# A change to a kernel

A Trainium2 kernel in raw Bass. Each change is traced through the code before it is run; then its result is given, and at the end why.

## The inputs

From the reference program:

~~~python
kernel_name = 'mk_sandwich_d1_jaxref_r4_8ac30d'
~~~

The reference program's inputs, by name, type and shape:

~~~text
L0_attn_x: float32 [4, 512, 512]
L0_attn_Wq: float32 [16, 32, 32]
L0_attn_Wdkv: float32 [16, 128, 32]
L0_attn_Wuk: float32 [16, 128, 32]
L0_attn_Wuv: float32 [16, 128, 32]
L0_attn_ln_g: float32 [16, 128]
L0_attn_ln_b: float32 [16, 128]
L0_attn_Wo_h: float32 [16, 32, 32]
L0_attn_Wo: float32 [512, 512]
L0_attn_bo: float32 [512]
L0_ffn_w_gate: int8 [512, 2048]
L0_ffn_w_up: int8 [512, 2048]
L0_ffn_w_down: int8 [2048, 512]
L0_ffn_s_gate: float32 [2048]
L0_ffn_s_up: float32 [2048]
L0_ffn_s_down: float32 [512]
~~~

## The kernel

This version passes the check below. Parts that the changes do not touch are left out, as marked.

~~~python
import math
from contextlib import ExitStack
import concourse.bass as bass
from concourse import mybir
P = 128
BATCH, SEQ, EMB = 4, 512, 512
HEADS, HD, LAT = 16, 32, 128
INTER = 2048
TOKENS = BATCH * SEQ
TILES = TOKENS // P
SEQ_TILES = SEQ // P
UNITS = BATCH * HEADS
GROUPS = EMB // P
GH = P // HD
ITILES = INTER // P
CHUNK = 512
CTILES = CHUNK // P
STACK = 3 * HD
EPS = 1e-5
QUADS = BATCH * GROUPS
# ... lines 21 to 36 stand in the diff
    if isinstance(value, int) and value <= 0:
        return
    eng.wait_ge(sem, value)
def wait_apart(eng, sem, value, tally):
# ... lines 41 to 49 left out
A_UNITS = [((a,), 3) for a in range(GH)] + [((a,), 2) for a in range(GH)] + [((0, 1), 1), ((2, 3), 1),
# ... lines 51 to 53 left out
B_AT, C_AT, EVAC_AT = 17, ((0, 23), (1, 30), (3, 30), (2, 30)), 32
# ... lines 55 to 57 left out
LEAD = 8
EARLY_LOW = 7
WARM = 8
MIX_AT = [113 + 11 * t for t in range(7)] + [186, 190, 193, 196, 199, 205, 209, 213, 217]
# ... lines 62 to 67 stand in the diff
def projection(slot, stages):
    step, at = divmod(slot + LEAD * ASLOTS, ASLOTS)
    for when, lag, fn in stages:
        if when == at and 0 <= step - lag < TILES:
# ... lines 72 to 74 left out
def mixing(slot, stages):
    for at, fn in stages:
        for t in range(TILES):
            if slot == MIX_AT[t] + (at if t < 7 else (at + 1) // 2):
                fn(t)
def feeding(slot, stages):
    for at, fn in stages:
        i, rest = divmod(slot - FEED_AT - at, 2)
        if rest == 0 and 0 <= i < ITILES:
            fn(i, i, i % 2)
def due(slot, at):
    n, rest = divmod(slot - at, ASLOTS)
    return n if rest == 0 and 0 <= n < QUADS else None
def block_kernel(nc, x, Wq, Wdkv, Wuk, Wuv, ln_g, ln_b, Wo_h, Wo, bo, w_gate, w_up, w_down,
                 s_gate, s_up, s_down, out):
    f32, f16, bf16 = mybir.dt.float32, mybir.dt.float16, mybir.dt.bfloat16
    ALU, ACT, AX = mybir.AluOpType, mybir.ActivationFunctionType, mybir.AxisListType
    ctx = ExitStack()
    with ctx:
        def sb(name, shape, dt):
            return ctx.enter_context(nc.sbuf_tensor(name, shape, dt))
        def sem(name):
            return ctx.enter_context(nc.semaphore(name))
        ident = sb("ident", [P, P], f32)
# ... lines 99 to 101 left out
        ones = sb("ones", [P, P], f32)
        halfneg = sb("halfneg", [P, 1], f32)
        vec = sb("vec", [P, 4 * HEADS], f32)
        sgate = sb("sgate", [P, ITILES], f32)
        sup = sb("sup", [P, ITILES], f32)
        kscale = sb("kscale", [P, 5], f32)
        keybiasT = sb("keybiasT", [P, GROUPS], f32)
        small = sb("small", [P, 4, 96], f32)
        scratch = sb("scratch", [P, 64], f32)
        p_nw = sb("p_nw", [P, 8, 2, HEADS], f32)
        rowmax = sb("rowmax", [P, 2, GH, SEQ_TILES], f32)
        NM = sb("NM", [P, 2, 2, GH * SEQ_TILES], f16)
        NMT = sb("NMT", [P, 2, HD], f16)
        Rc = sb("Rc", [P, SEQ // HD], f32)
# ... lines 116 to 127 stand in the diff
        SK = nc.dram_tensor("SK", (QUADS, P, 2, SEQ), f16).ap()
        NMD = nc.dram_tensor("NMD", (2, P, HD), f16).ap()
        def flat(t):
            names = "abcd"[:len(t.shape) - 1]
            return t[(slice(None),) * len(t.shape)].rearrange(f"p {' '.join(names)} -> p ({' '.join(names)})") \
                if len(names) > 1 else t[:, :]
        def carve(t, start, shape, dt=f32):
            n = math.prod(shape)
            words = n if dt == f32 else n // 2
            f = flat(t)
            v = f[:, start:start + words] if t.dtype == f32 else f[:, 2 * start:2 * (start + words)].bitcast(f32)
            v = v if dt == f32 else v.bitcast(dt)
            names = "abcd"[:len(shape)]
            return v.rearrange(f"p ({' '.join(names)}) -> p {' '.join(names)}",
                               **{k: s for k, s in zip(names[1:], shape[1:])}) if len(shape) > 1 else v
        wdkv_sb = carve(REG_P, 0, [EMB])
        wuk_sb = carve(REG_P, 512, [EMB])
        wuv_sb = carve(REG_P, 1024, [EMB])
        bdq = carve(REG_P, 1536, [GROUPS, P])
        bdo = carve(REG_P, 2048, [GROUPS, P])
        wo_nat = carve(REG_P, 2560, [GROUPS, EMB])
        bdqT = carve(REG_P, 4608, [GROUPS, P])
        bdoT = carve(REG_P, 5120, [GROUPS, P])
        wukT = carve(REG_P, 5632, [GROUPS, P])
        wuvT = carve(REG_P, 6144, [GROUPS, P])
# ... lines 153 to 159 stand in the diff
        p_ks = carve(REG_W, 2560, [2, 2, SEQ], f16)
        p_xsT = carve(REG_W, 3584, [2, GROUPS, SEQ])
        p_x = carve(REG_W, 8192, [4, EMB])
        p_ln = carve(REG_W, 10240, [4, EMB])
        prob = carve(REG_P, 0, [2, B_COUNT, 512])
        o_x = carve(REG_W, 8192, [2, EMB])
        o_y = carve(REG_W, 9216, [2, EMB])
# ... lines 167 to 180 stand in the diff
        def bank16(n):
            return PS[:, n, :].bitcast(f16)
        def diagonal(n, rows):
            return PS[rows, n, :].rearrange("p (g c) -> p g c", c=P)[:, :, rows]
        def by_head(ap):
            return ap.rearrange("p (h c) -> p h c", c=HD)
        def q_stack(n):
            return STK[:, n % 3, 0, :, :]
        def k_stack(n):
            return STK[:, n % 3, 1, :, :]
        tally = sem("tally")
        consts_ready = sem("consts_ready")
# ... lines 193 to 200 left out
        setup_pe = sem("setup_pe")
        setup_dve = sem("setup_dve")
        setup_act = sem("setup_act")
# ... lines 204 to 221 left out
        p_xsT_ready = sem("p_xsT_ready")
# ... lines 223 to 241 left out
        c_done = sem("c_done")
        o_copied = sem("o_copied")
        s_T = sem("s_T")
# ... lines 245 to 250 stand in the diff
        o_y_chain = sem("o_y_chain")
        o_y_stats = sem("o_y_stats")
        o_y_rstd = sem("o_y_rstd")
# ... lines 254 to 263 left out
        o_x2T_done = sem("o_x2T_done")
        o_x2T_ready = sem("o_x2T_ready")
# ... lines 266 to 287 left out
        def gram_and_values(t):
            at = 4 if t < PAIRED else 6
# ... lines 290 to 365 left out
        def _(pool):
# ... lines 367 to 380 left out
            def x_low(t):
                pool.wait_ge(p_xhi_ready, t + 1)
                pool.tensor_tensor(p_xs[:, t % 2, :, 1, :], p_xT[:, t % 2, :, :], p_xs[:, t % 2, :, 0, :],
                                   ALU.subtract).then_inc(p_xlo_ready, 1)
            def inverse(t):
                pool.wait_ge(p_var_eps, t + 1)
                wait(pool, p_value_ready, t - 7)
                pool.tensor_tensor(p_nw[:, t % 8, 1, :], p_nw[:, t % 8, 0, :], halfneg[:, :].to_broadcast([P, HEADS]),
                                   ALU.pow).then_inc(p_inverse, 1)
            def scaled_x(t):
                pool.wait_ge(p_inverse, t + 1)
                pool.tensor_tensor(by_head(p_ln[:, t % 4, :]), by_head(p_ln[:, t % 4, :]), across(p_nw[:, t % 8, 1, :]),
                                   ALU.mult).then_inc(p_scaled, 1)
            def value(t):
                pool.wait_ge(p_value_raw, t + 1)
                pool.tensor_tensor(V[:, t, :, :], V[:, t, :, :], across(p_nw[:, t % 8, 1, :]), ALU.mult)\
# ... lines 397 to 405 left out
                    p, blocks = p.rearrange("p (i c) -> p i c", c=P)[:, 0:4:2, :], [[0, 2], [1, P]]
                pool.affine_select(out=p, in_=p, compare_op=ALU.is_ge, fill=0.0, base=0, pattern=blocks,
                                   channel_multiplier=-1).then_inc(b_ready, 1)
# ... lines 409 to 415 stand in the diff
                    for parity in range(2):
                        pool.wait_ge(k_stored[parity], 16 * QUADS // 2)
                        pool.wait_ge(x_stored[parity], 16 * TILES // 2)
                pool.dma_start(w_gu[:, m, k, :], (w_gate, w_up)[m][P * k:P * k + P, :]).then_inc(wgu_in, 16)
            def load_down():
                pool.wait_ge(c_done, QUADS)
                pool.wait_ge(b_done, B_COUNT * QUADS)
# ... lines 423 to 432 left out
            def x2_low(t):
                pool.wait_ge(o_hi_ready, t + 1)
                pool.tensor_tensor(o_parts[:, t % 2, 1, :], o_x2[:, t % 2, :], o_parts[:, t % 2, 0, :],
                                   ALU.subtract).then_inc(o_lo_ready, 1)
            def fused_low(n, i, u):
                pool.wait_ge(fhi_ready, n + (1 + PRIMED))
                pool.tensor_tensor(fused[:, 1, bass.ds(i, 1), :].rearrange("p a t -> p (a t)"), f_prod[:, u, :],
                                   fused[:, 0, bass.ds(i, 1), :].rearrange("p a t -> p (a t)"),
                                   ALU.subtract).then_inc(flo_ready, 1)
            x_scale(0)
            pool.wait_ge(p_rstd, 1)
            for n in range(3):
                wait(pool, stack_ones, n)
# ... lines 446 to 450 left out
            for slot in range(-LEAD * ASLOTS, SLOTS):
                n, k = divmod(slot - B_AT - 1, ASLOTS)
                if 0 <= n < QUADS and k < B_COUNT:
                    causal(n, k)
                projection(slot, [(3, -1, since(EARLY, x_scale)), (4, 2, since(EARLY_LOW, x_low)), (8, 2, inverse),
                                  (9, 2, scaled_x), (3, 6, since(SEQ_TILES, value))])
                if slot in (2, 5, 8, 11):
                    value((slot - 2) // 3)
# ... lines 459 to 464 stand in the diff
                    load_gate_up(GATE_UP_AT.index(slot))
                if slot == FEED_AT + 10:
                    load_down()
            def finish(c):
                for u in range(CTILES):
# ... lines 470 to 472 left out
                    pool.tensor_scalar(st[:, 8:9], st[:, 7:8], EPS, None, ALU.add).then_inc(y_pool, 1)
# ... lines 474 to 477 left out
                    pool.tensor_scalar(st[:, 10:11], st[:, 6:7], st[:, 9:10], -1.0, ALU.mult, ALU.mult)\
# ... lines 479 to 486 left out
        def _(act):
            def ln(t):
# ... lines 489 to 491 left out
                act.activation(p_ln[:, t % 4, :], p_x[:, t % 4, :], ACT.Identity,
                               scale=st[:, 9:10], bias=st[:, 10:11]).then_inc(p_ln_ready, 1)
            def xT(t):
                act.wait_ge(p_T_done, t + 1)
                wait(act, p_N_done, t - 1)
                wait(act, p_xlo_ready, t - 1)
                act.activation(p_xT[:, t % 2, :, :].rearrange("p g c -> p (g c)"), bank(6), ACT.Copy)\
                    .then_inc(p_xT_ready, 1)
            def x_high(t):
# ... lines 501 to 503 left out
                act.activation(p_xs[:, t % 2, :, 0, :], p_xT[:, t % 2, :, :], ACT.Copy).then_inc(p_xhi_ready, 1)
            def value_raw(t):
                act.wait_ge(p_N_done, t + 1)
                act.activation(V[:, t, :, :].rearrange("p (g a) d -> p g (a d)", g=GROUPS), gram_and_values(t)[:, 1, :, :],
                               ACT.Copy).then_inc(p_value_raw, 1)
            def scaled_xT(t):
                b, s = divmod(t, SEQ_TILES)
                act.wait_ge(p_sT_done, t + 1)
                wait(act, p_K_done, GROUPS * (b - 1))
                act.activation(p_xsT[:, b % 2, :, P * s:P * s + P], bank(7).rearrange("p (g c) -> p g c", c=P),
                               ACT.Copy).then_inc(p_xsT_ready, 1)
            def key_high(n):
                act.wait_ge(p_K_done, n + 1)
                if n == 0:
                    act.wait_ge(setup_dve, nth(SETUP_DVE, "keybias"))
                if n >= 2:
                    stored(act, k_stored, n - 2)
                act.activation(p_ks[:, n % 2, 0, :], bank(6), ACT.Identity,
# ... lines 522 to 528 stand in the diff
            def exps(n, k):
                v = B_COUNT * n + k
                act.wait_ge(b_done, v + 1)
                if v == 0:
                    act.wait_ge(setup_dve, nth(SETUP_DVE, "bounds"))
                wait(act, c_done, n - 1)
                act.activation(prob[:, n % 2, k, :], bank(2 + v % 2), ACT.Exp, scale=kscale[:, 2:3])\
# ... lines 536 to 542 stand in the diff
                act.activation(o_y[:, t % 2, :], o_y[:, t % 2, :], ACT.Identity,
                               scale=st[:, 9:10], bias=st[:, 10:11]).then_inc(o_y_ln, 1)
            def x2_high(t):
                act.wait_ge(o_x2_ready, t + 1)
                wait(act, o_x2T_done, t - 1)
                act.activation(o_parts[:, t % 2, 0, :], o_x2[:, t % 2, :], ACT.Copy).then_inc(o_hi_ready, 1)
            def x2_T(t):
                b, s = divmod(t, SEQ_TILES)
                act.wait_ge(o_x2T_done, t + 1)
                act.activation(x2T[:, GROUPS * b:GROUPS * b + GROUPS, s, :, :],
                               bank16(7).rearrange("p (h k c) -> p k h c", h=2, c=P), ACT.Copy).then_inc(o_x2T_ready, 1)
            def silu(n, i, u):
                act.wait_ge(gate_done, n + 1)
                act.wait_ge(fuse_ready, n + 1)
                act.activation(f_silu[:, u, :], bank(u), ACT.Silu, scale=sgate[:, bass.ds(i, 1)]).then_inc(silu_ready, 1)
            def fused_high(n, i, u):
                act.wait_ge(fuse_ready, n + (1 + PRIMED))
                act.activation(fused[:, 0, bass.ds(i, 1), :].rearrange("p a t -> p (a t)"),
                               f_prod[:, u, :], ACT.Copy).then_inc(fhi_ready, 1)
# ... lines 562 to 564 left out
            act.wait_ge(setup_dve, nth(SETUP_DVE, "bdzero"))
# ... lines 566 to 575 left out
            act.wait_ge(setup_pe, nth(SETUP_PE, "G"))
            for a in range(GH):
                rows = slice(HD * a, HD * a + HD)
                last = act.activation(GMN[rows, :, 0, rows], diagonal(4, rows), ACT.Copy, scale=1.0 / LAT)
            last.then_inc(setup_act, 1)
            act.wait_ge(setup_pe, nth(SETUP_PE, "N"))
            for a in range(GH // 2):
                rows = slice(HD * a, HD * a + HD)
                last = act.activation(GMN[rows, :, 2, rows], diagonal(7, rows), ACT.Copy)
            last.then_inc(setup_act, 1)
            x_high(0)
            act.activation(scratch[:, 60:61], ident[:, 0:1], ACT.Exp)
            for primed in (silu_ready, fhi_ready, y_ln):
                act.sem_inc(primed, PRIMED)
            for slot in range(-LEAD * ASLOTS, SLOTS):
                n = due(slot, EVAC_AT)
                if n is not None:
                    copied(n)
                n, k = divmod(slot - B_AT, ASLOTS)
                if 0 <= n < QUADS and k < B_COUNT:
                    exps(n, k)
                projection(slot, [(1, 0, since(1, ln)), (0, 7, key_high), (6, 2, value_raw), (8, 1, since(1, xT)),
                                  (9, 1, since(1, x_high)), (9, 3, scaled_xT)])
                k, rest = divmod(slot - WO_AT - 1, 2)
                if rest == 0 and 0 <= k < GROUPS:
# ... lines 601 to 606 stand in the diff
                feeding(slot, [(1, silu), (3, fused_high)])
            def finish(c):
                for u in range(CTILES):
                    st = small[:, u % 2, 64:]
                    act.wait_ge(y_rstd, c * CTILES + (u + 1))
                    act.activation(f_y[:, u % 2, :], f_y[:, u % 2, :], ACT.Identity,
                                   scale=st[:, 9:10], bias=st[:, 10:11]).then_inc(y_ln, 1)
# ... lines 614 to 623 left out
        def _(dve):
            links = [0]
            def link(ins):
                links[0] += 1
                ins.then_inc(setup_chain, 1)
                dve.wait_ge(setup_chain, links[0])
            def absolute(out, a):
                return dve.scalar_tensor_tensor(out, a, -1.0, a, ALU.mult, ALU.max)
# ... lines 632 to 649 left out
            def x_low(t):
                dve.wait_ge(p_xhi_ready, t + 1)
                dve.tensor_tensor(p_xs[:, t % 2, :, 1, :], bank(6).rearrange("p (g c) -> p g c", c=P),
                                  p_xs[:, t % 2, :, 0, :], ALU.subtract).then_inc(p_xlo_ready, 1)
            g, b = vec[:, 0:HEADS], vec[:, HEADS:2 * HEADS]
            dve.memset(ones[:, :], 1.0).then_inc(setup_dve, 1)
            dve.memset(bdo, 0.0)
            dve.memset(bdq, 0.0).then_inc(setup_dve, 1)
# ... lines 658 to 660 left out
            dve.wait_ge(setup_pe, nth(SETUP_PE, "mean"))
            dve.scalar_tensor_tensor(wc, bank(0), -1.0 / LAT, wdkv_sb, ALU.mult, ALU.add).then_inc(setup_dve, 1)
            x_shift(0)
            def copy_out(name, n, dst):
                dve.wait_ge(setup_pe, nth(SETUP_PE, name))
                dve.tensor_copy(dst, PS[:, n, 0:dst.shape[1]]).then_inc(setup_dve, 1)
# ... lines 667 to 669 left out
            copy_out("vecT", 5, vec[:, :])
            dve.wait_ge(setup_dve, nth(SETUP_DVE, "vecT"))
            absolute(scratch[:, 0:16], g)
            link(absolute(scratch[:, 16:32], b))
            link(dve.scalar_tensor_tensor(scratch[:, 32:48], scratch[:, 0:16], LATENT_MAX, scratch[:, 16:32],
                                          ALU.mult, ALU.add))
# ... lines 676 to 681 stand in the diff
            x_shift(1)
            dve.wait_ge(consts_ready, 10)
            dve.wait_ge(setup_pe, nth(SETUP_PE, "N"))
            for a in range(GH // 2, GH):
                rows = slice(HD * a, HD * a + HD)
                last = dve.tensor_copy(GMN[rows, :, 2, rows], diagonal(7, rows))
            last.then_inc(setup_dve, 1)
            for t in range(2, EARLY):
                statistics(t)
            def product(t):
                dve.wait_ge(p_G_done, t + 1)
                wait(dve, p_var_ready, t)
# ... lines 694 to 696 left out
            def variance(t):
                dve.wait_ge(p_prod_ready, t + 1)
                wait(dve, p_value_ready, t - 7)
                dve.tensor_reduce(p_nw[:, t % 8, 0, :], by_head(p_prod), AX.X, ALU.add).then_inc(p_var_ready, 1)
            def var_eps(t):
                dve.wait_ge(p_var_ready, t + 1)
                a = p_nw[:, t % 8, 0, :]
                dve.tensor_scalar(a, a, 0.0, EPS, ALU.max, ALU.add).then_inc(p_var_eps, 1)
# ... lines 705 to 712 left out
            def leftovers(t):
                if t == 0:
# ... lines 715 to 717 left out
                    dve.tensor_tensor(by_head(gA), by_head(bank(1)), across(g), ALU.mult).then_inc(setup_dve, 1)
                    dve.wait_ge(setup_pe, nth(SETUP_PE, "fuseT"))
                    dve.tensor_reduce(scratch[0:1, 17:18], bank(2)[0:1, 0:P], AX.X, ALU.max).then_inc(setup_dve, 1)
                if t == 1:
                    dve.wait_ge(setup_pe, nth(SETUP_PE, "keybound"))
# ... lines 723 to 725 left out
                    dve.tensor_scalar(kscale[:, 2:3], kscale[:, 0:1], 1.0 / math.sqrt(LAT), None, ALU.mult)\
                        .then_inc(setup_dve, 1)
                    dve.tensor_tensor(by_head(bA), by_head(bank(1)), across(b), ALU.mult).then_inc(setup_dve, 1)
                if t == 2:
                    dve.wait_ge(setup_pe, nth(SETUP_PE, "M"))
                    for a in range(GH):
                        rows = slice(HD * a, HD * a + HD)
                        last = dve.tensor_scalar(GMN[rows, :, 1, rows], diagonal(3, rows), kscale[rows, 1:2], None,
                                                 ALU.mult)
                    last.then_inc(setup_dve, 1)
                    dve.tensor_tensor(by_head(bU), by_head(bank(0)), across(b), ALU.mult).then_inc(setup_dve, 1)
                if t == 3:
                    dve.wait_ge(setup_pe, nth(SETUP_PE, "keybias"))
                    dve.tensor_scalar(keybiasT[:, :], PS[:, 1, 0:GROUPS], kscale[:, 1:2], None, ALU.mult)\
                        .then_inc(setup_dve, 1)
                    dve.wait_ge(setup_pe, nth(SETUP_PE, "fuseall"))
                    dve.tensor_scalar(scratch[:, 18:19], bank(2)[:, 0:1], 1e-30, RAW_BOUND ** 2 / FUSE_BOUND,
                                      ALU.max, ALU.mult).then_inc(setup_dve, 1)
# ... lines 744 to 749 stand in the diff
                    dve.tensor_scalar(sgate[:, :], vec[:, 32:48], 1.0 / X2_SCALE, None, ALU.mult)
# ... lines 751 to 756 stand in the diff
                w = (s + 1) * P
                dve.wait_ge(a_done, u + 1)
                if j == 0:
                    wait(dve, nm_chain, 2 * n - 2)
                dve.tensor_reduce(rowmax[:, n % 2, heads[0]:heads[-1] + 1, s],
                                  PS[:, u % 2, 0:len(heads) * w].rearrange("p (i c) -> p i c", c=w),
                                  AX.X, ALU.max).then_inc(a_read, 1)
            def negmax(n):
                top = rowmax[:, n % 2, :, :].rearrange("p a s -> p (a s)")
                dve.wait_ge(a_read, A_COUNT * (n + 1))
                wait(dve, nm_ready, n - 1)
                dve.tensor_scalar(NM[:, n % 2, 0, :], top, -1.0, None, ALU.mult).then_inc(nm_chain, 1)
                dve.wait_ge(nm_chain, 2 * n + 1)
                dve.scalar_tensor_tensor(NM[:, n % 2, 1, :], top, -1.0, NM[:, n % 2, 0, :],
                                         ALU.mult, ALU.subtract).then_inc(nm_chain, 1)
# ... lines 772 to 776 left out
            def sums_T(n):
                dve.wait_ge(c_done, n + 1)
                wait(dve, s_inverse, n)
                dve.transpose(T1[:, :], bank(5)).then_inc(s_T, 1)
            def sums_inverse(n):
                dve.wait_ge(s_T, n + 1)
                wait(dve, s_spread, n)
                dve.reciprocal(Rc[:, :], T1[:, :].rearrange("p (j c) -> p j c", c=HD)[:, :, 0]).then_inc(s_inverse, 1)
            def sums_spread(n):
                dve.wait_ge(s_inverse, n + 1)
                wait(dve, o_scaled, n)
                dve.transpose(RA[:, :].rearrange("p (j c) -> p j c", c=HD),
                              Rc[:, :].unsqueeze(2).to_broadcast([P, SEQ // HD, HD])).then_inc(s_spread, 1)
            def y(t):
                if t == 0:
# ... lines 792 to 798 stand in the diff
                dve.bn_stats(small[:, t % 4, 16:22], o_y[:, t % 2, :]).then_inc(o_y_chain, 1)
            def y_aggregate(t):
                dve.wait_ge(o_y_chain, 2 * t + 1)
                dve.bn_aggr(small[:, t % 4, 22:24], small[:, t % 4, 16:22]).then_inc(o_y_chain, 1)
            def y_var_eps(t):
                dve.wait_ge(o_y_chain, 2 * t + 2)
                dve.tensor_scalar(small[:, t % 4, 24:25], small[:, t % 4, 23:24], EPS, None, ALU.add)\
                    .then_inc(o_y_stats, 1)
            def y_mean_shift(t):
                st = small[:, t % 4, 16:]
                dve.wait_ge(o_y_rstd, t + 1)
                dve.tensor_scalar(st[:, 10:11], st[:, 6:7], st[:, 9:10], -1.0, ALU.mult, ALU.mult)\
                    .then_inc(o_y_shift, 1)
            def x1_sum(t):
                dve.wait_ge(o_x_in[t % 2], (t // 2 + 1) * 16)
                dve.wait_ge(o_y_ln, t + 1)
                dve.tensor_tensor(x1[:, t, :], o_y[:, t % 2, :], o_x[:, t % 2, :], ALU.add).then_inc(o_x1_raw, 1)
# ... lines 816 to 830 left out
            def x2(t):
                st = small[:, t % 4, 32:]
                dve.wait_ge(o_x1_shift, t + 1)
                wait(dve, o_lo_ready, t - 1)
                if t == 0:
                    dve.wait_ge(p_sT_done, TILES)
                dve.tensor_scalar(o_x2[:, t % 2, :], x1[:, t, :], st[:, 9:10],
                                  st[:, 10:11], ALU.mult, ALU.add).then_inc(o_x2_ready, 1)
            def fuse(n, i, u):
# ... lines 840 to 842 left out
                dve.scalar_tensor_tensor(f_prod[:, u, :], bank(2 + u), sup[:, bass.ds(i, 1)], f_silu[:, u, :],
                                         ALU.mult, ALU.mult).then_inc(fuse_ready, 1)
# ... lines 845 to 847 left out
            for slot in range(-LEAD * ASLOTS, SLOTS):
                n, j = divmod(slot, ASLOTS)
                if 0 <= n < QUADS:
                    maxima(n, j)
                    if j == A_COUNT - 1:
                        negmax(n)
                projection(slot, [(0, 0, since(2, x_shift)), (0, -1, since(EARLY, x_stats)),
                                  (1, -1, since(EARLY, x_aggregate)), (2, -1, since(EARLY, x_var_eps)), (1, 7, key_low), (5, 2, product),
# ... lines 856 to 861 stand in the diff
                        stage(n)
                mixing(slot, [(4, y), (4, y_bn), (4, y_aggregate), (4, y_var_eps), (6, y_mean_shift), (7, x1_sum),
                              (7, x1_bn), (8, x1_aggregate), (8, x1_var_eps), (10, x1_mean_shift), (10, x2)])
                feeding(slot, [(2, fuse)])
            def finish(c):
                def add_residual(u):
                    t = c * CTILES + u
                    dve.wait_ge(y_ln, t + (1 + PRIMED))
                    dve.tensor_tensor(f_out[:, u, :], f_y[:, u % 2, :],
                                      x1[:, bass.ds(t, 1), :].rearrange("p a e -> p (a e)"), ALU.add)\
# ... lines 872 to 894 left out
        def _(pe):
            def transposes(n, src):
                for g in range(GROUPS):
                    last = pe.transpose(PS[:, n, P * g:P * g + P], src(g), ident[:, :])
                last.then_inc(setup_pe, 1)
            def products(n, lhs, rhs):
                for g in range(GROUPS):
                    last = pe.matmul(PS[:, n, P * g:P * g + P], lhs(g), rhs(g), start=True, stop=True)
                last.then_inc(setup_pe, 1)
# ... lines 904 to 907 left out
            def xln_T(t):
                pe.wait_ge(p_ln_ready, t + 1)
                wait(pe, p_xT_ready, t)
                wait(pe, p_xlo_ready, min(t, EARLY_LOW))
                wait(pe, p_klo_ready, t - 5)
                if t > PAIRED:
                    pe.wait_ge(p_prod_ready, t)
                for g in range(GROUPS):
                    last = pe.transpose(PS[:, 6, P * g:P * g + P], p_ln[:, t % 4, P * g:P * g + P], ident[:, :])
                last.then_inc(p_T_done, 1)
            def gram_values(t):
                if t == 0:
                    pe.wait_ge(setup_dve, nth(SETUP_DVE, "N"))
                    pe.wait_ge(setup_act, nth(SETUP_ACT, "N"))
# ... lines 922 to 927 stand in the diff
                for m, done in ((0, p_G_done), (1, p_N_done)):
                    for g in range(GROUPS):
                        last = pe.matmul(gram_and_values(t)[:, m, g, :], p_xT[:, t % 2, g, :], GMN[:, g, 2 * m, :],
                                         start=True, stop=True)
                    last.then_inc(done, 1)
            def scaled_T(t):
                pe.wait_ge(p_scaled, t + 1)
                wait(pe, p_xsT_ready, t)
                if t == 5:
                    pe.wait_ge(setup_act, nth(SETUP_ACT, "woT3"))
                if t == 6:
                    pe.wait_ge(setup_act, nth(SETUP_ACT, "bo"))
                if PAIRED <= t + 1 < TILES:
                    pe.wait_ge(p_value_raw, t + 2)
                for g in range(GROUPS):
                    last = pe.transpose(PS[:, 7, P * g:P * g + P], p_ln[:, t % 4, P * g:P * g + P], ident[:, :])
                last.then_inc(p_sT_done, 1)
            def keys(n):
                b, g = divmod(n, GROUPS)
                if n == 0:
                    pe.wait_ge(setup_dve, nth(SETUP_DVE, "M"))
                pe.wait_ge(p_xsT_ready, SEQ_TILES * (b + 1))
                pe.wait_ge(p_xT_ready, min(n + 6, TILES))
                pe.wait_ge(p_xlo_ready, min(n + 6, EARLY_LOW))
                wait(pe, p_klo_ready, n)
                wait(pe, o_y_raw, n - 11)
                if PAIRED <= n + 4 < TILES:
                    pe.wait_ge(p_prod_ready, n + 5)
                pe.matmul(bank(6), GMN[:, g, 1, :], p_xsT[:, b % 2, g, :], start=True, stop=True).then_inc(p_K_done, 1)
            def leftovers(t):
                if t == 0:
                    pe.wait_ge(setup_dve, nth(SETUP_DVE, "bdqT"))
                    products(1, group_of(wukT), group_of(bdqT))
                    pe.transpose(bank(2)[0:1, 0:P], scratch[:, 16:17], ident[:, :]).then_inc(setup_pe, 1)
                if t == 1:
                    pe.wait_ge(setup_dve, nth(SETUP_DVE, "fusered"))
                    pe.matmul(bank(2), ones[:, :], absA, start=True, stop=True).then_inc(setup_pe, 1)
                    products(3, tile_of(wc), tile_of(gA))
                if t == 2:
                    pe.wait_ge(setup_dve, nth(SETUP_DVE, "bA"))
                    for g in range(GROUPS):
                        last = pe.matmul(PS[:, 1, g:g + 1], tile_of(bA)(g), ones[:, 0:1], start=True, stop=True)
                    last.then_inc(setup_pe, 1)
                    pe.matmul(bank(2)[:, 0:1], ones[0:1, :], scratch[0:1, 17:18], start=True, stop=True)\
                        .then_inc(setup_pe, 1)
# ... lines 973 to 978 stand in the diff
                    pe.wait_ge(p_xsT_ready, 5)
                else:
                    pe.wait_ge(setup_act, nth(SETUP_ACT, f"woT{k - 1}"))
                transposes(7, lambda g: wo_nat[:, g, P * k:P * k + P])
            def output_bias(i):
                if i == 0:
                    pe.wait_ge(p_xsT_ready, 6)
# ... lines 986 to 992 stand in the diff
                u = A_COUNT * n + j
# ... lines 994 to 1000 stand in the diff
                for i, a in enumerate(heads):
                    pe.matmul(PS[:, u % 2, w * i:w * i + w], q_stack(n)[0:STACK, a, P * s:P * s + P],
                              k_stack(n)[0:STACK, a, 0:w], start=(i == 0), stop=False)
# ... lines 1004 to 1006 left out
            def shifted(n, k):
                v = B_COUNT * n + k
                ps = bank(2 + v % 2)
                q, key = q_stack(n), k_stack(n)
                rows = slice(0, STACK + 2)
                if k == 0:
                    pe.wait_ge(nm_in[n % 3], 16 * (n // 3 + 1))
                    pe.wait_ge(stack_ones, 3)
                    pe.wait_ge(setup_dve, nth(SETUP_DVE, "fusebound"))
                wait(pe, b_exp, v - 1)
                if k < 4:
                    last = pe.matmul(ps, key[rows, k, 0:P], q[rows, k, :], start=True, stop=True)
                elif k < 8:
                    a = k - 4
                    pe.matmul(ps[:, 0:384], key[rows, a, P:2 * P], q[rows, a, P:SEQ], start=True, stop=False)
                    last = pe.matmul(ps[:, 384:512], key[rows, a, 3 * P:SEQ], q[rows, a, 3 * P:SEQ],
                                     start=False, stop=True)
                else:
                    for i in range(2):
                        a = 2 * (k - 8) + i
                        last = pe.matmul(ps[:, 256 * i:256 * i + 256], key[rows, a, 2 * P:3 * P],
                                         q[rows, a, 2 * P:SEQ], start=(i == 0), stop=(i == 1))
                last.then_inc(b_done, 1)
            def weighted(n, t):
                b, g = divmod(n, GROUPS)
                pe.wait_ge(b_ready, B_COUNT * n + P_READY[t])
                if t == 0:
                    pe.wait_ge(p_value_ready, SEQ_TILES * (b + 1))
                    pe.wait_ge(p_prod_ready, PAIRED)
                    pe.wait_ge(p_value_raw, PAIRED)
                    wait(pe, o_copied, n)
                    wait(pe, s_T, n)
# ... lines 1039 to 1058 stand in the diff
                pe.wait_ge(o_lo_ready, t + 1)
                wait(pe, o_x2T_ready, t)
                pe.wait_ge(p_xsT_ready, TILES)
                for part in range(2):
                    for k in range(GROUPS):
                        at = P * (part * GROUPS + k)
                        last = pe.transpose(bank16(7)[:, at:at + P], o_parts[:, t % 2, part, P * k:P * k + P],
                                            ident16[:, :])
                last.then_inc(o_x2T_done, 1)
            def hidden(m, n, i, u, c):
                pe.wait_ge((silu_ready, fuse_ready)[m], n + 1)
                for k in range(GROUPS):
                    for part in range(2):
                        last = pe.matmul(bank(2 * m + u).rearrange("p (s t) -> p s t", t=P),
# ... lines 1073 to 1075 left out
                last.then_inc((gate_done, up_done)[m], 1)
            def gate(n, i, u):
                if n == 0:
                    pe.wait_ge(wgu_in, 32 * GROUPS)
                    pe.wait_ge(o_x2T_ready, CTILES)
                    pe.wait_ge(a_read, A_COUNT * QUADS)
                    pe.wait_ge(b_exp, B_COUNT * (QUADS - 1))
# ... lines 1083 to 1087 left out
            def down(c, u):
                pe.wait_ge(y_read, c * CTILES + (u + 1))
                for i in range(ITILES):
                    if u == 0 and i in (0, ITILES - 2, ITILES - 1):
                        pe.wait_ge(flo_ready, c * ITILES + (max(i + 1, ITILES - 2) + PRIMED))
                    for part in range(2):
                        last = pe.matmul(bank(4 + u % 2), fused[:, part, i, P * u:P * u + P],
# ... lines 1095 to 1104 left out
            pe.transpose(PS[:, 5, 0:64], vec_rows[0:64, :], ident[0:64, 0:64]).then_inc(setup_pe, 1)
            pe.wait_ge(wuv_in, 16)
            transposes(2, tile_of(wuv_sb))
            pe.wait_ge(bdo_in, 16 * GH)
            transposes(7, group_of(bdo))
            xln_T(0)
            pe.wait_ge(setup_dve, nth(SETUP_DVE, "Wc"))
            pe.wait_ge(setup_act, nth(SETUP_ACT, "bdoT"))
# ... lines 1113 to 1116 left out
            pe.wait_ge(bdq_in, 16 * GH)
            transposes(3, group_of(bdq))
            pe.wait_ge(setup_dve, nth(SETUP_DVE, "gU"))
            products(7, tile_of(wc), tile_of(gU))
            pe.sem_inc(down_done, 1)
            for slot in range(-LEAD * ASLOTS, SLOTS):
                n, j = divmod(slot, ASLOTS)
                if 0 <= n < QUADS:
                    scores(n, j)
                projection(slot, [(3, 2, gram_values), (7, 1, since(1, xln_T)), (8, 3, scaled_T), (10, 6, keys), (10, 2, leftovers)])
                k, rest = divmod(slot - WO_AT, 2)
                if rest == 0 and 0 <= k < GROUPS:
# ... lines 1129 to 1134 stand in the diff
                for t, at in C_AT:
                    n = due(slot, at)
                    if n is not None:
                        weighted(n, t)
                mixing(slot, [(g, lambda t, g=g: project(t, g)) for g in range(GROUPS)] + [(14, x2_transposes)])
                feeding(slot, [(0, gate), (1, up)])
                u, rest = divmod(slot - DOWN_AT, 2)
                if rest == 0 and 0 <= u < CTILES:
                    if u == 0:
                        pe.wait_ge(wdn_in, 32)
                        pe.wait_ge(o_copied, QUADS)
                        pe.wait_ge(s_T, QUADS)
# ... lines 1147 to 1174 left out
~~~

## The check

Each version is built for the chip and then run in the instruction-level simulator with its race detector on. The run must end, and the outputs must be finite and agree with the reference within bounds. A version can fail by a data race, a semaphore race, a deadlock, NaN or inf, wrong values, a read of memory that it has not written, or a refusal by the build. The simulator fills memory that was never written with NaN and refuses most reads of bytes that still belong to an earlier tile.

## Change 1, to the kernel above

~~~diff
--- before.py
+++ after.py
@@ -21,16 +21,20 @@
 ASLOTS = 11
 X2_SCALE = 2048.0
 KEY_BOUND = 256.0
+VALUE_BOUND = 16384.0
+WO_BOUND = 16384.0
 LATENT_MAX = 11.5
 FUSE_BOUND = 32000.0
 RAW_BOUND = 2.0 ** 16
 NEG = -1e30
 EARLY = 3
 SETUP_PE = ["mean", "vecT", "wuvT", "bdoT", "U", "G", "wukT", "bdqT", "N", "A", "fuseT",
-            "keybound", "M", "keybias", "fuseall", "vb", "woT0", "woT1", "woT2", "woT3", "bo"]
-SETUP_DVE = ["ones", "bdzero", "Wc", "vecT", "gU", "fusemax", "N", "wukT", "bdqT", "absA", "gA", "fusered",
-             "bounds", "bA", "M", "bU", "keybias", "fusebound", "vb"]
-SETUP_ACT = ["wuvT", "bdoT", "G", "N", "woT0", "woT1", "woT2", "woT3", "bo"]
+            "keybound", "M", "keybias", "fuseall", "vb", "valuebound", "woT0", "woT1", "woT2", "woT3", "bo",
+            "wopeakT", "wopeakall"]
+SETUP_DVE = ["ones", "bdzero", "Wc", "vecT", "gU", "absU", "fusemax", "N", "wukT", "bdqT", "absA", "gA", "fusered",
+             "bounds", "bA", "M", "bU", "keybias", "fusebound", "vb", "valuebound", "wopeak", "wopeakred", "woscale",
+             "wolow0", "wolow1", "wolow2", "wolow3"]
+SETUP_ACT = ["wuvT", "bdoT", "G", "N", "woT0", "woT1", "woT2", "woT3", "bo", "wohigh0", "wohigh1", "wohigh2", "wohigh3"]
 def nth(order, name):
     return order.index(name) + 1
 def wait(eng, sem, value):
@@ -62,6 +66,7 @@
 GATE_UP_AT = [163 + 3 * n for n in range(2 * GROUPS)]
 FEED_AT = 191
 WO_AT, BO_AT = 0, 11
+PEAK_AT, PEAK_ROW_AT, PEAK_ALL_AT, SPLIT_AT = 15, 55, 66, 70
 DOWN_AT = FEED_AT + 2 * ITILES
 SLOTS = DOWN_AT + 8
 PAIRED = 8
@@ -116,12 +121,15 @@
         T1 = sb("T1", [P, SEQ], f32)
         RA = sb("RA", [P, SEQ], f32)
         GMN = sb("GMN", [P, GROUPS, 3, P], f32)
-        WoT = sb("WoT", [P, GROUPS, EMB], f32)
+        WoT = sb("WoT", [P, 2, GROUPS, EMB], f16)
+        O32 = sb("O32", [P, SEQ], f32)
+        wsum = sb("wsum", [P, HD], f32)
+        unscale = sb("unscale", [P, 4], f32)
         bo_all = sb("bo_all", [P, EMB], f32)
         sdown = sb("sdown", [P, EMB], f32)
         REG_W = sb("REG_W", [P, 3 * GROUPS * INTER], f16)
         V = sb("V", [P, TILES, HEADS, HD], f32)
-        OT = sb("OT", [P, QUADS, SEQ], f32)
+        OT = sb("OT", [P, QUADS, 2, SEQ], f16)
         STK = sb("STK", [P, 3, 2, GH, SEQ], f16)
         REG_P = sb("REG_P", [P, 2 * B_COUNT * 512], f32)
         SX = nc.dram_tensor("SX", (BATCH, P, 2 * GROUPS, SEQ), f16).ap()
@@ -153,7 +161,8 @@
         wc = carve(REG_P, 6656, [EMB])
         vb_sb = carve(REG_P, 7168, [GROUPS, P])
         vec_rows = carve(REG_P, 7680, [P])
-        gA, bA, absA, gU, bU = (carve(OT, EMB * n, [EMB]) for n in range(5))
+        gA, bA, absA, gU, bU, absU = (carve(OT, EMB * n, [EMB]) for n in range(6))
+        wo_f32 = carve(OT, 12 * EMB, [GROUPS, EMB])
         p_prod = carve(REG_W, 0, [EMB])
         p_xT = carve(REG_W, 512, [2, GROUPS, P])
         p_xs = carve(REG_W, 1536, [2, 2 * GROUPS, P], f16).rearrange("p b (g h) c -> p b g h c", h=2)
@@ -167,14 +176,14 @@
         o_x2 = carve(REG_W, 10240, [2, EMB])
         o_parts = carve(REG_W, 11264, [2, 2, EMB], f16)
         x1 = carve(V, 0, [TILES, EMB])
-        x2T = flat(OT).bitcast(f16).rearrange("p (q s h c) -> p q s h c", s=SEQ_TILES, h=2, c=P)
+        x2T = flat(OT).rearrange("p (q s h c) -> p q s h c", s=SEQ_TILES, h=2, c=P)
         w_gu = REG_W[:, 0:2 * GROUPS * INTER].rearrange("p (m k n) -> p m k n", m=2, k=GROUPS)
         fused = carve(REG_P, 0, [2, ITILES, CHUNK], f16)
         f_silu = carve(STK, 2048, [2, CHUNK])
         f_prod = carve(STK, 0, [2, CHUNK])
         f_y = carve(STK, 1024, [2, EMB])
         w_dn = [carve(t, at, [ITILES // 2, EMB], f16) for t, at in ((REG_P, 8192), (STK, 3072))]
-        f_out = WoT[:, :, :]
+        f_out = carve(WoT, 0, [GROUPS, EMB])
         PS = ctx.enter_context(nc.psum_tensor("PS", [P, 8, 512], f32))
         def bank(n):
             return PS[:, n, :]
@@ -245,6 +254,8 @@
         s_inverse = sem("s_inverse")
         s_spread = sem("s_spread")
         o_scaled = sem("o_scaled")
+        o_high = sem("o_high")
+        o_low = sem("o_low")
         o_x_in = [sem(f"o_x_in{n}") for n in range(2)]
         o_proj_done = sem("o_proj_done")
         o_y_raw = sem("o_y_raw")
@@ -409,7 +420,10 @@
             def scaled(n):
                 pool.wait_ge(o_copied, n + 1)
                 pool.wait_ge(s_spread, n + 1)
-                pool.tensor_tensor(OT[:, n, :], OT[:, n, :], RA[:, :], ALU.mult).then_inc(o_scaled, 1)
+                pool.tensor_tensor(O32[:, :], O32[:, :], RA[:, :], ALU.mult).then_inc(o_scaled, 1)
+            def outputs_low(n):
+                pool.wait_ge(o_high, n + 1)
+                pool.tensor_tensor(OT[:, n, 1, :], O32[:, :], OT[:, n, 0, :], ALU.subtract).then_inc(o_low, 1)
             def load_gate_up(n):
                 m, k = divmod(n, GROUPS)
                 if n == 0:
@@ -459,6 +473,9 @@
                 n = due(slot, EVAC_AT + 3)
                 if n is not None:
                     scaled(n)
+                n = due(slot, EVAC_AT + 5)
+                if n is not None:
+                    outputs_low(n)
                 mixing(slot, [(5, y_scale), (9, x1_scale), (12, x2_low)])
                 feeding(slot, [(4, fused_low)])
                 if slot in GATE_UP_AT:
@@ -522,7 +539,10 @@
                                bias=keybiasT[:, n % GROUPS:n % GROUPS + 1]).then_inc(p_khi_ready, 1)
             def output_weights(k):
                 act.wait_ge(setup_pe, nth(SETUP_PE, f"woT{k}"))
-                act.activation(WoT[:, k, :], bank(7), ACT.Copy).then_inc(setup_act, 1)
+                act.activation(wo_f32[:, k, :], bank(7), ACT.Copy).then_inc(setup_act, 1)
+            def output_weights_high(k):
+                act.wait_ge(setup_dve, nth(SETUP_DVE, "woscale"))
+                act.activation(WoT[:, 0, k, :], wo_f32[:, k, :], ACT.Copy, scale=unscale[:, 2:3]).then_inc(setup_act, 1)
             def output_bias():
                 act.wait_ge(setup_pe, nth(SETUP_PE, "bo"))
                 act.activation(bo_all[:, :], bank(7), ACT.Copy).then_inc(setup_act, 1)
@@ -536,7 +556,11 @@
                     .then_inc(b_exp, 1)
             def copied(n):
                 act.wait_ge(c_done, n + 1)
-                act.activation(OT[:, n, :], bank(4), ACT.Copy).then_inc(o_copied, 1)
+                wait(act, o_low, n)
+                act.activation(O32[:, :], bank(4), ACT.Copy).then_inc(o_copied, 1)
+            def outputs_high(n):
+                act.wait_ge(o_scaled, n + 1)
+                act.activation(OT[:, n, 0, :], O32[:, :], ACT.Copy).then_inc(o_high, 1)
             def y_norm(t):
                 st = small[:, t % 4, 16:]
                 act.wait_ge(o_y_shift, t + 1)
@@ -601,6 +625,12 @@
                     output_weights(k)
                 if slot == BO_AT + GROUPS + 1:
                     output_bias()
+                n = due(slot, EVAC_AT + 4)
+                if n is not None:
+                    outputs_high(n)
+                k, rest = divmod(slot - SPLIT_AT, ASLOTS)
+                if rest == 0 and 0 <= k < GROUPS:
+                    output_weights_high(k)
                 mixing(slot, [(6, y_norm), (11, x2_high), (15, x2_T)])
                 if slot == FEED_AT + 3:
                     act.wait_ge(c_done, QUADS)
@@ -676,6 +706,8 @@
             statistics(1)
             dve.wait_ge(setup_pe, nth(SETUP_PE, "U"))
             dve.tensor_tensor(by_head(gU), by_head(bank(0)), across(g), ALU.mult).then_inc(setup_dve, 1)
+            dve.wait_ge(setup_dve, nth(SETUP_DVE, "gU"))
+            absolute(absU, gU).then_inc(setup_dve, 1)
             link(dve.tensor_tensor(scratch[:, 0:16], vec[:, 32:48], vec[:, 48:64], ALU.mult))
             link(absolute(scratch[:, 0:16], scratch[:, 0:16]))
             dve.tensor_reduce(scratch[:, 16:17], scratch[:, 0:16], AX.X, ALU.max).then_inc(setup_dve, 1)
@@ -744,6 +776,11 @@
                 if t == 4:
                     dve.wait_ge(setup_pe, nth(SETUP_PE, "vb"))
                     dve.tensor_copy(vb_sb.rearrange("p g c -> p (g c)"), bank(0)).then_inc(setup_dve, 1)
+                    dve.wait_ge(setup_pe, nth(SETUP_PE, "valuebound"))
+                    link(dve.tensor_reduce(unscale[:, 0:1], bank(3), AX.X, ALU.max))
+                    link(dve.tensor_scalar(unscale[:, 0:1], unscale[:, 0:1], 1e-30, LATENT_MAX / VALUE_BOUND,
+                                           ALU.max, ALU.mult))
+                    dve.tensor_scalar(wsum[:, :], ones[:, 0:HD], unscale[:, 0:1], None, ALU.mult).then_inc(setup_dve, 1)
                 if t == 7:
                     dve.wait_ge(setup_dve, nth(SETUP_DVE, "fusebound"))
                     link(dve.reciprocal(scratch[:, 19:20], scratch[:, 18:19]))
@@ -751,6 +788,26 @@
                     dve.tensor_scalar(sup[:, :], vec[:, 48:64], scratch[:, 19:20], 1.0 / X2_SCALE, ALU.mult, ALU.mult)
                     dve.wait_ge(rows_in, 32)
                     dve.tensor_scalar(sdown[:, :], sdown[:, :], scratch[:, 18:19], None, ALU.mult)
+            def output_weight_peak(k, low):
+                dve.wait_ge(setup_act, nth(SETUP_ACT, f"woT{k}"))
+                at = 24 + k if low else 20 + k
+                dve.tensor_reduce(scratch[:, at:at + 1], wo_f32[:, k, :], AX.X, ALU.min if low else ALU.max)
+            def output_weight_peaks():
+                link(dve.scalar_tensor_tensor(scratch[:, 28:32], scratch[:, 24:28], -1.0, scratch[:, 20:24],
+                                              ALU.mult, ALU.max))
+                dve.tensor_reduce(scratch[:, 32:33], scratch[:, 28:32], AX.X, ALU.max).then_inc(setup_dve, 1)
+            def output_weight_peak_row():
+                dve.wait_ge(setup_pe, nth(SETUP_PE, "wopeakT"))
+                dve.tensor_reduce(scratch[0:1, 33:34], bank(7)[0:1, 0:P], AX.X, ALU.max).then_inc(setup_dve, 1)
+            def output_weight_scale():
+                dve.wait_ge(setup_pe, nth(SETUP_PE, "wopeakall"))
+                link(dve.tensor_scalar(unscale[:, 1:2], bank(7)[:, 0:1], 1e-30, 1.0 / WO_BOUND, ALU.max, ALU.mult))
+                dve.tensor_scalar(unscale[:, 3:4], unscale[:, 0:1], unscale[:, 1:2], None, ALU.mult)
+                dve.reciprocal(unscale[:, 2:3], unscale[:, 1:2]).then_inc(setup_dve, 1)
+            def output_weights_low(k):
+                dve.wait_ge(setup_act, nth(SETUP_ACT, f"wohigh{k}"))
+                dve.scalar_tensor_tensor(WoT[:, 1, k, :], wo_f32[:, k, :], unscale[:, 2:3], WoT[:, 0, k, :],
+                                         ALU.mult, ALU.subtract).then_inc(setup_dve, 1)
             def maxima(n, j):
                 u = A_COUNT * n + j
                 heads, s = A_UNITS[j]
@@ -792,7 +849,7 @@
                     dve.wait_ge(p_ln_ready, TILES)
                 dve.wait_ge(o_proj_done, t + 1)
                 wait(dve, o_x1_raw, t - 1)
-                dve.tensor_tensor(o_y[:, t % 2, :], bank(6), bo_all[:, :], ALU.add)\
+                dve.scalar_tensor_tensor(o_y[:, t % 2, :], bank(6), unscale[:, 3:4], bo_all[:, :], ALU.mult, ALU.add)\
                     .then_inc(o_y_raw, 1)
             def y_bn(t):
                 dve.wait_ge(o_y_raw, t + 1)
@@ -856,6 +913,19 @@
                                   (6, 2, variance), (6, 2, var_eps)])
                 projection(slot, [(7, 3, leftovers), (7, 2, query_weights),
                                   (8, 1, lambda t: x_low(t) if t < EARLY_LOW else None)])
+                for low, at in ((False, PEAK_AT), (True, PEAK_AT + 3)):
+                    k, rest = divmod(slot - at, ASLOTS)
+                    if rest == 0 and 0 <= k < GROUPS:
+                        output_weight_peak(k, low)
+                if slot == PEAK_ROW_AT - 1:
+                    output_weight_peaks()
+                if slot == PEAK_ROW_AT + 1:
+                    output_weight_peak_row()
+                if slot == PEAK_ALL_AT + 1:
+                    output_weight_scale()
+                k, rest = divmod(slot - SPLIT_AT - 1, ASLOTS)
+                if rest == 0 and 0 <= k < GROUPS:
+                    output_weights_low(k)
                 for at, stage in ((0, sums_T), (1, sums_inverse), (2, sums_spread)):
                     n = due(slot, EVAC_AT + at)
                     if n is not None:
@@ -922,6 +992,10 @@
                 pe.wait_ge(p_xT_ready, t + 1)
                 wait(pe, p_prod_ready, t)
                 wait(pe, p_value_raw, t)
+                if t == 11:
+                    pe.wait_ge(setup_dve, nth(SETUP_DVE, "wopeakred"))
+                if t == 12:
+                    pe.wait_ge(setup_dve, nth(SETUP_DVE, "woscale"))
                 if t >= PAIRED:
                     pe.wait_ge(p_xsT_ready, t - 1)
                     pe.wait_ge(p_klo_ready, t - 4)
@@ -973,6 +1047,7 @@
                 if t == 3:
                     pe.wait_ge(setup_dve, nth(SETUP_DVE, "bU"))
                     products(0, tile_of(bU), lambda g: ones[:, :])
+                    pe.matmul(bank(3), ones[:, :], absU, start=True, stop=True).then_inc(setup_pe, 1)
             def output_weights(k):
                 if k == 0:
                     pe.wait_ge(wo_in, 16)
@@ -986,7 +1061,7 @@
                     pe.wait_ge(rows_in, 32)
                     last = pe.matmul(bank(7), ones[0:1, :], bo_all[0:1, :], start=True, stop=False)
                 else:
-                    last = pe.matmul(bank(7), vb_sb[:, i - 1, :], WoT[:, i - 1, :], start=False, stop=(i == GROUPS))
+                    last = pe.matmul(bank(7), vb_sb[:, i - 1, :], wo_f32[:, i - 1, :], start=False, stop=(i == GROUPS))
                 if i == GROUPS:
                     last.then_inc(setup_pe, 1)
             def scores(n, j):
@@ -994,7 +1069,7 @@
                 heads, s = A_UNITS[j]
                 w = (s + 1) * P
                 if u == 0:
-                    pe.wait_ge(setup_dve, nth(SETUP_DVE, "vb"))
+                    pe.wait_ge(setup_dve, nth(SETUP_DVE, "valuebound"))
                 if j == 0:
                     pe.wait_ge(stack_in[n % 3], 96 * (n // 3 + 1))
                 wait(pe, a_read, u - 1)
@@ -1039,20 +1114,32 @@
                 for part in range(2):
                     for a in range(GH):
                         k, at, w = P_AT[t](a)
-                        stationary = V[:, SEQ_TILES * b + t, GH * g + a, :] if part == 0 else ones[:, 0:HD]
+                        stationary = V[:, SEQ_TILES * b + t, GH * g + a, :] if part == 0 else wsum[:, :]
                         last = pe.matmul(PS[HD * a:HD * a + HD, 4 + part, SEQ - w:SEQ], stationary,
                                          prob[:, n % 2, k, at:at + w], start=(t == 0), stop=(t == 2))
                 if t == C_AT[-1][0]:
                     last.then_inc(c_done, 1)
+            def output_weight_peak_row():
+                pe.wait_ge(setup_dve, nth(SETUP_DVE, "wopeak"))
+                pe.wait_ge(p_xsT_ready, 10)
+                pe.transpose(bank(7)[0:1, 0:P], scratch[:, 32:33], ident[:, :]).then_inc(setup_pe, 1)
+            def output_weight_peak_all():
+                pe.wait_ge(setup_dve, nth(SETUP_DVE, "wopeakred"))
+                pe.wait_ge(p_xsT_ready, 11)
+                pe.matmul(bank(7)[:, 0:1], ones[0:1, :], scratch[0:1, 33:34], start=True, stop=True).then_inc(setup_pe, 1)
             def project(t, g):
                 b, s = divmod(t, SEQ_TILES)
+                if t == 0 and g == 0:
+                    pe.wait_ge(setup_act, nth(SETUP_ACT, "wohigh3"))
+                    pe.wait_ge(setup_dve, nth(SETUP_DVE, "wolow3"))
                 if g == 0:
-                    pe.wait_ge(o_scaled, GROUPS * (b + 1))
+                    pe.wait_ge(o_low, GROUPS * (b + 1))
                     wait(pe, o_y_raw, t)
                     pe.wait_ge(p_klo_ready, min(t + 12, QUADS))
                     pe.wait_ge(p_prod_ready, TILES)
-                last = pe.matmul(bank(6), OT[:, GROUPS * b + g, P * s:P * s + P], WoT[:, g, :],
-                                 start=(g == 0), stop=(g == GROUPS - 1))
+                for i, (part, weights) in enumerate(((0, 0), (0, 1), (1, 0))):
+                    last = pe.matmul(bank(6), OT[:, GROUPS * b + g, part, P * s:P * s + P], WoT[:, weights, g, :],
+                                     start=(g == 0 and i == 0), stop=(g == GROUPS - 1 and i == 2))
                 if g == GROUPS - 1:
                     last.then_inc(o_proj_done, 1)
             def x2_transposes(t):
@@ -1129,6 +1216,10 @@
                     output_weights(k)
                 if 0 <= slot - BO_AT <= GROUPS:
                     output_bias(slot - BO_AT)
+                if slot == PEAK_ROW_AT:
+                    output_weight_peak_row()
+                if slot == PEAK_ALL_AT:
+                    output_weight_peak_all()
                 n, k = divmod(slot - B_AT, ASLOTS)
                 if 0 <= n < QUADS and k < B_COUNT:
                     shifted(n, k)
~~~

### Trace

1. The diff in order.
 - Constants: VALUE_BOUND and WO_BOUND, longer SETUP_PE, SETUP_DVE and SETUP_ACT lists, PEAK/SPLIT slots.
 - Buffers: WoT becomes f16 `[2, GROUPS, EMB]`, OT becomes f16 `[QUADS, 2, SEQ]`; O32, wsum and unscale are new.
 - Carves: absU and wo_f32 lie in OT; x2T drops its bitcast; f_out is carved from WoT.
 - Semaphores o_high and o_low.
 - Pool: `scaled` on O32, new `outputs_low`.
 - ACT: output_weights to wo_f32, weight high parts, `copied` to O32, `outputs_high`.
 - DVE: absU, valuebound, weight peaks, weight scale, low parts, `y` with unscale.
 - PE: valuebound matmul in bank 3, peak row and peak all in bank 7, three-term `project`.

2. Sizes and overlays in OT. OT is 16*2*512 = 16384 f16, or 8192 words, the same bytes as before. wo_f32 covers words 6144 to 8191, which are quads 12 to 15. Is it overwritten before its last reader? `outputs_high(12)` falls at slot 132+36 = 168; `output_weights_low(3)` at 70+1+33 = 104. The chain `outputs_high(12)` <- o_scaled 13 <- s_spread 13 passes through DVE instructions behind slot 104. absU is words 2560 to 3071, quad 5; PE reads it in leftovers(3), and `scores` waits for "valuebound". Both close.

3. absU and bank 3. `dve.wait_ge(setup_dve, nth(SETUP_DVE, "gU"))` precedes `absolute(absU, gU)`. PE's matmul into bank 3 follows the wait for "bU", listed after "M", so the DVE reads of diagonal(3) are finished. The DVE read of bank 3 counts into "valuebound", for which `scores` waits at u == 0, ahead of `shifted`. wsum is written in the same step. Closed.

4. Bank 7 for the peaks. The transpose at slot 55 waits `p_xsT_ready` 10, so scaled_xT(9) has read bank 7; scaled_T(9) had waited for p_value_raw 11. gram_values(11) at slot 58 waits "wopeakred", set after the DVE read. At slot 66 the matmul waits p_xsT_ready 11, and gram_values(12) at slot 69 waits "woscale". Scratch columns 20 to 27 are read at slot 54; the last peak is at slot 51. Between them `negmax` waits on a_read, which later DVE work increments, if A_COUNT is 11; its line is left out. No failure is shown.

5. O32, first and later trips. `copied(0)` waits o_low 0, which returns at once. `scaled(0)` waits o_copied 1 and s_spread 1; `outputs_high(0)` waits o_scaled 1; `outputs_low(0)` waits o_high 1; `copied(1)` at slot 43 waits o_low 1, from slot 37. Every reuse of O32 is covered. Slots 32, 35, 36 and 37 run forward, so there is no cycle. For batch 3, o_low 16 comes at slot 165+37 = 202, and project(12) starts at slot 205. That is in time.

6. Scaling. unscale 0 is the value bound over 16384; wsum multiplies the denominator by it, so normalised outputs stay within 16384 and fit f16. Weights are divided by unscale 1, and `y` multiplies by unscale 3, the product. The bias uses wo_f32 unscaled. The arithmetic agrees. GpSimd touches only SBUF in its new instructions; the Trainium skill's PSUM page says it cannot reach PSUM.

7. x2T over OT. Does `x2_T(t)` still overwrite only columns that `project` has consumed? x2T is `(q s h c)` with s=4, h=2, c=128: `x2_T(t)` writes f16 offsets 256s to 256s+255 in each quad of batch b. In the f32 OT, tile s was words 128s to 128s+127, exactly f16 256s to 256s+255, so each tile overwrote its own consumed columns. Now the high part of tile s lies at f16 128s to 128s+127 and the low part at 512+128s. Hence `x2_T` with s=0 covers the high parts of tiles 0 and 1; s=1 covers f16 256 to 511, the high parts of tiles 2 and 3; s=2 and s=3 cover low parts.

8. First trips. x2_transposes(0) is at slot 113+14 = 127; project(1, 3) is issued earlier in that slot, so x2_T(0) at 128 follows the last read of tile 1. x2_T(1) is at slot 139, after project(2) at 135 to 138. But project(3) runs at slots 146 to 149 and reads high columns 384 to 511 of quads 0 to 3, which x2_T(1) has replaced with x2 data. Is the order forced? `shifted` at slot 145 waits for an exps that ACT issued behind x2_T(1), so write precedes read, and tile 3 gets finite wrong sums.

9. Late trips, batch 2. MIX_AT[11] = 199, offsets halved: project(11, g) is at 199, 200, 200, 201. MIX_AT[9] = 193: x2_transposes(9) is at 193+7 = 200, behind project(11, 1) and (11, 2); x2_T(9) is at 193+8 = 201. x2_T(9), s=1, waits `o_x2T_done` 10 and writes quads 8 to 11, f16 256 to 511. project(11, 3) at slot 201 reads quad 11, high columns 384 to 511. Does anything order these? For g == 3 `project` has no wait; its waits sit under `if g == 0`. The last exps are at slot 191, so that chain is gone. The up matmul at slot 200 waits fuse_ready, from older silu work. The next PE wait on x2_T(9) is `wait(pe, o_x2T_ready, t)` in x2_transposes(10), slot 203, after the read. ACT's write starts from the transposes, which PE issues before project(11, 3). Nothing joins them.

10. Batch 3, last trip. x2_transposes(13) is at slot 216, x2_T(13) at 217, project(15, g) at 217 to 219. project(15, 0) waits o_y_raw 15, from y(14) at slot 215, and other old counts. The printed gate and up waits of those slots concern silu and fuse work of earlier indices, ahead of x2_T(13) on ACT. Here every g of project(15) reads bytes that x2_T(13) writes, unordered. The Trainium skill's overview says engines run in parallel and meet only at semaphores, so the pair is a race.

11. Weighing. The overlay of x2T on the split OT is broken for the fourth tile of each batch. For tiles 3 and 7 the exps chain orders the overwrite ahead of the read, giving wrong but finite values that only the final comparison would see. For tiles 11 and 15 no semaphore orders ACT's write against PE's read of the same SBUF bytes, on any schedule. The race detector should meet this during the run, before outputs are compared; wrong values are the second candidate.

Verdict before the run: it fails with a data race (chance of passing: 3 in 100).

### Result

The version failed with a data race.

~~~text
RaceCondition: Single-core race (core 0)
WRITE(OT) without proper synchronization with prior op READ(OT) which is PE instruction #1856, but this WRITE is only synchronized with PE instructions through #1846.
Prior Instruction I-6950 :  PE Matmult out=[dt.float32@PS_set+3072:[[4096, 128], [1, 512]]] in=[dt.float16@WoT_set+3584:[[4096, 128], [1, 512]], dt.float16@OT_set+11648:[[16384, 128], [1, 128]]] start_tensor_calc=False stop_tensor_calc=False tile_size=(128, 128) tile_position=(0, 0) 
Current Instruction I-2322 : ACT Activation wait:S[o_x2T_done]>=10 out=[dt.float16@OT_set+8448:[[16384, 128], [1024, 4], [1, 256]]] in=[dt.float16@PS_set+7168:[[8192, 128], [128, 4], [512, 2], [1, 128]], 0, 1, 0] func=ActivationFunctionType.Copy  update:S[o_x2T_ready]++1
~~~

## Trying a fix

Step 9 found this. `OT_set+11648` is quad 11, high part, column 384, and `WoT_set+3584` is low weights, g 3: `project(11, 3)`. The write at 8448 with `o_x2T_done` 10 is `x2_T(9)`. The split `OT` needs each tile's two parts inside that tile's 256 halfwords.

~~~diff
--- before.py
+++ after.py
@@ -130,5 +130,5 @@
         REG_W = sb("REG_W", [P, 3 * GROUPS * INTER], f16)
         V = sb("V", [P, TILES, HEADS, HD], f32)
-        OT = sb("OT", [P, QUADS, 2, SEQ], f16)
+        OT = sb("OT", [P, QUADS, SEQ_TILES, 2, P], f16)
         STK = sb("STK", [P, 3, 2, GH, SEQ], f16)
         REG_P = sb("REG_P", [P, 2 * B_COUNT * 512], f32)
@@ -424,5 +424,6 @@
             def outputs_low(n):
                 pool.wait_ge(o_high, n + 1)
-                pool.tensor_tensor(OT[:, n, 1, :], O32[:, :], OT[:, n, 0, :], ALU.subtract).then_inc(o_low, 1)
+                pool.tensor_tensor(OT[:, n, :, 1, :], O32[:, :].rearrange("p (s c) -> p s c", c=P),
+                                   OT[:, n, :, 0, :], ALU.subtract).then_inc(o_low, 1)
             def load_gate_up(n):
                 m, k = divmod(n, GROUPS)
@@ -561,5 +562,6 @@
             def outputs_high(n):
                 act.wait_ge(o_scaled, n + 1)
-                act.activation(OT[:, n, 0, :], O32[:, :], ACT.Copy).then_inc(o_high, 1)
+                act.activation(OT[:, n, :, 0, :], O32[:, :].rearrange("p (s c) -> p s c", c=P),
+                               ACT.Copy).then_inc(o_high, 1)
             def y_norm(t):
                 st = small[:, t % 4, 16:]
@@ -1139,5 +1141,5 @@
                     pe.wait_ge(p_prod_ready, TILES)
                 for i, (part, weights) in enumerate(((0, 0), (0, 1), (1, 0))):
-                    last = pe.matmul(bank(6), OT[:, GROUPS * b + g, part, P * s:P * s + P], WoT[:, weights, g, :],
+                    last = pe.matmul(bank(6), OT[:, GROUPS * b + g, s, part, :], WoT[:, weights, g, :],
                                      start=(g == 0 and i == 0), stop=(g == GROUPS - 1 and i == 2))
                 if g == GROUPS - 1:
~~~

Tile s of a quad now holds its high and low parts at halfwords 256s to 256s+255, exactly what `x2_T` of that tile overwrites. That write already follows `o_proj_done` of the same tile through the `y` to `x2` chain, so tiles 3, 7, 11 and 15 are all covered. The size, the carves and every semaphore count stay. The remaining risks are a left-out reader of `OT` with the old indices, or a later fault in the tail or the values that this race hid; both look small. Chance of passing: 90 in 100.

The patched version passed the check.

The pass confirms that the new tile order of `OT` removes the reported race and that the outputs agree with the reference; the patched version was not run on a chip. The patch cures the fault: each `x2_T` replaces only its own tile's two parts. It adds no wait and keeps the high and low split. The four hunks belong together, and none was tested alone. The printed lines show no other place to mend.

## Why change 1 failed

A view laid over a reused buffer may overwrite only bytes whose last read is ordered ahead of the write. Before the change, f32 tile s filled exactly the bytes of x2T tile s, and the chain from `o_proj_done` to `o_x2T_done` ordered that reuse.

A chip would be harmed (not run): by the code, tiles 3 and 7 read replaced data, and the Trainium skill's overview says engines run in parallel and meet only through semaphores.

The trace in hindsight. Step 9 decided it, and step 7's layout arithmetic gave the cause. Both hold.

Recounted: MIX_AT[9]+7 = 200, MIX_AT[9]+8 = 201, `project(11, g)` at 199, 200, 200, 201. All agree.

The result settles that nothing orders step 9's pair. Step 10's tile 15 race and the wrong sums of step 8 and tile 7 were not shown by a run. The patched version has neither: tile s now lies wholly within the bytes of its own x2T tile.

Step 4 rested on a left-out A_COUNT line and said so. Step 8's ordering through `exps` and step 9's last exps at slot 191 use B_COUNT, whose line is also left out.

To carry over. When a buffer is split into high and low parts while another view reuses its bytes, recompute per tile which bytes the reuse overwrites and which later tiles still have to read them.
